# A change to a kernel

A Trainium2 kernel in raw Bass. Each change is traced through the code before it is run; then its result is given, and at the end why.

## The inputs

The reference program's inputs, by name, type and shape:

~~~text
x: float32 [8, 256, 128]
ctx_1024: float32 [8, 256, 128]
g_xattn: float32 [2]
g_ffn: float32 [2]
L0_xattn_igate_w: float32 [8, 384]
L0_xattn_igate_b: float32 [8]
L0_xattn_fgate_w: float32 [8, 384]
L0_xattn_fgate_b: float32 [8]
L0_xattn_ln_scale: float32 [128]
L0_ffn_gate_w: float32 [128, 8]
L0_ffn_w1: float32 [8, 128, 512]
L0_ffn_w3: float32 [8, 128, 512]
L0_ffn_w2: float32 [8, 512, 128]
L1_xattn_Wq: float32 [128, 128]
L1_xattn_bq: float32 [128]
L1_xattn_Wk: float32 [128, 128]
L1_xattn_bk: float32 [128]
L1_xattn_Wv: float32 [128, 128]
L1_xattn_bv: float32 [128]
L1_xattn_We: float32 [8, 128, 128]
L1_xattn_be: float32 [8, 128]
L1_xattn_Wo: float32 [128, 128]
L1_xattn_bo: float32 [128]
L1_ffn_router_weight: float32 [16, 128]
L1_ffn_e_bias: float32 [16]
L1_ffn_gate_w: float32 [16, 64, 128]
L1_ffn_up_w: float32 [16, 64, 128]
L1_ffn_down_w: float32 [16, 128, 64]
L1_ffn_sh_gate_w: float32 [128, 128]
L1_ffn_sh_up_w: float32 [128, 128]
L1_ffn_sh_down_w: float32 [128, 128]
~~~

## The kernel

This version passes the check below. Parts that the changes do not touch are left out, as marked.

~~~python
from contextlib import ExitStack
import concourse.bass as bass
from concourse import mybir
P = 128
B, S, D = 8, 256, 128
T = B * S
NT = T // P
CH = S // P
H0, DH0 = 8, 16
VW = DH0 + 1
BH = B * H0
E0, F0 = 8, 512
FC0 = F0 // P
NBLK = (2 * T + E0 * (P - 1)) // P
NBLK += NBLK % 2
H1, DH1 = 16, 8
HG, HJ = 4, 4
ST = P // HJ
NU = 2 * CH * HG
SM = 3 * DH1
EO = 8
E1, I1, K1 = 16, 64, 4
# ... lines 23 to 25 left out
TT = 512
LN_EPS = 1e-5
NORM_EPS = 1e-6
NEG = -1.0e30
LOWEST = -3.0e38
ROOT_GUESS = 0x5f3759df
ALU = mybir.AluOpType
ACT = mybir.ActivationFunctionType
AX = mybir.AxisListType
# ... lines 35 to 39 left out
def layout(widths):
    at, out = 0, {}
    for name, w in widths:
        out[name] = (at, at + w)
        at += w
    return out, at
CONST, NCONST = layout([
    ("ident", P), ("future", P), ("before", P), ("of_seq", B), ("neg_of_head", H0),
    ("of_head", H0), ("quarter_of_head", H0), ("quarter_block", H0 * VW), ("block_start", NT), ("result_row", NT), ("spare_row", NBLK),
    ("not_first", P), ("block_index", NBLK * E0), ("rev8", E0),
    ("query_lo", 1), ("key_lo", 1), ("expert_cols", (FC1 - 1) * P),
])
PARAM, NPARAM = layout([
    ("gwq", 2 * H0), ("gwk", 2 * H0), ("gwv", 2 * H0), ("gate_b", 2), ("ln_scale", D), ("gates", 4),
    ("router0", E0), ("router1", E1), ("e_bias", E1), ("bq", HG), ("bk", HG), ("bv", D),
    ("wv", D), ("wo", D), ("be", EO), ("bo", D),
])
def rd(ap):
    return ap.bitcast(F32R)
class Chain:
    def __init__(self, eng, sem):
        self.eng, self.sem, self.base, self.n, self.turn, self.per = eng, sem, 0, 0, None, 0
    def enter(self, turn, per):
        self.base, self.n, self.turn, self.per = self.base + self.n, 0, turn, per
    def leave(self, turns):
        assert self.n == self.per, (self.n, self.per)
        self.base, self.n, self.turn = self.base + turns * self.per, 0, None
    def value(self):
        return self.base + self.n if self.turn is None else self.turn * self.per + (self.base + self.n)
    def link(self, ins):
        ins.then_inc(self.sem, 1)
        self.n += 1
        self.eng.wait_ge(self.sem, self.value())
def ge(eng, sem, value):
    if not (isinstance(value, int) and value <= 0):
        eng.wait_ge(sem, value)
def pipelined(eng, n, stages, extra=None, peel=0):
    least, most = min(lag for _, lag in stages), max(lag for _, lag in stages)
    first = most + peel
    def turn(k, parity):
        for stage, lag in stages:
            if not isinstance(k, int) or 0 <= k - lag < n + (stage is extra):
                stage(k - lag, (parity - lag) % 2)
    passes = (n + least - first) // 2
    for k in range(least, first):
        turn(k, k % 2)
    with eng.Fori(0, passes) as it:
        for i in range(2):
            turn(it * 2 + (first + i), (first + i) % 2)
    for k in range(first + 2 * passes, n + most):
        turn(k, k % 2)
def turns(eng, n, ahead, behind, peel, turn):
    first = behind + peel
    passes = (n - ahead - first) // 2
    for k in range(-ahead, first):
        turn(k, k % 2)
    with eng.Fori(0, passes) as it:
        for i in range(2):
            turn(it * 2 + (first + i), (first + i) % 2)
    for k in range(first + 2 * passes, n + behind):
        turn(k, k % 2)
def among(b, n):
    return not isinstance(b, int) or 0 <= b < n
def loads(b, i, units):
    return units * (b // 2 + 1) if isinstance(b, int) else (b - i) * (units // 2) + units
def build(nc, a, scr_x, scr_y, out, stage=9):
    es = ExitStack()
    with es:
        def sb(name, shape, dt=F32, stack=es):
            return stack.enter_context(nc.sbuf_tensor(name, shape, dt))
        def sem(name):
            return es.enter_context(nc.semaphore(name))
        ps = [es.enter_context(nc.psum_tensor(f"bank{i}", [P, 512], F32)) for i in range(4)]
        pw = [es.enter_context(nc.psum_tensor(f"wide{i}", [P, 1024], F32)) for i in range(2)]
        con = sb("con", [P, NCONST])
        par = sb("par", [P, NPARAM])
        x = sb("x", [P, NT, D])
        xn = sb("xn", [P, NT, D])
        xT = sb("xT", [P, T])
        ctxT = sb("ctxT", [P, T])
        st = sb("st", [P, NT, 6])
        lnw = sb("lnw", [P, 8, NT])
        tg = sb("tg", [P, 4])
        ctS = [sb(f"ctS{i}", [P, S]) for i in range(2)]
        before_bf = sb("before_bf", [P, P], BF16)
        ones_bf = sb("ones_bf", [P, P], BF16)
        def C(name):
            return con[:, CONST[name][0]:CONST[name][1]]
        def A(name):
            return par[:, PARAM[name][0]:PARAM[name][1]]
        ffn = ExitStack()
        wh = sb("w13h", [P, 2 * E0 * F0], F32, ffn)
        wl = sb("w13l", [P, 2 * E0 * F0], F32, ffn)
        ml = ExitStack()
        wst = [sb(f"wst{i}", [P, F0], F32, ml) for i in range(2)]
# ... lines 135 to 149 left out
        LS = [sb(f"LS{i}", [P, 3 * P], F32, ml) for i in range(2)]
# ... lines 151 to 258 left out
        s_E = sem("exponent_in_psum")
        s_D = sem("decay_matrix_ready")
        s_S = sem("scores_in_psum")
        s_C = sem("weighted_scores_ready")
        s_ks = sem("decayed_keys_ready")
        s_st = sem("state_in_psum")
        s_stm = sem("state_copied")
        s_I = sem("state_part_in_psum")
        s_It = sem("state_part_scaled")
        s_PV = sem("head_sums_in_psum")
        s_num = sem("head_sums_copied")
        s_w = [sem(f"weights_{i}_loaded") for i in range(2)]
        s_wh = sem("weights_hi_ready")
# ... lines 272 to 361 left out
        def _(sp):
# ... lines 363 to 370 left out
            for b in range(B):
                sp.wait_ge(s_gT, b // 2 + 1)
                for k in range(2):
                    sp.dma_start(g64[b * H0:(b + 1) * H0, k, :],
                                 xn_gates(xn)[k * H0:(k + 1) * H0, b * S:(b + 1) * S]).then_inc(s_g64, 16)
            with sp.Fori(0, B // 2) as it:
                for i in range(2):
                    sp.wait_ge(s_free, it * 2 + (i + 1))
# ... lines 379 to 395 left out
            def load_block(j, i):
                ge(sp, s_T, j - 1)
                sp.dma_start(xg[i][:], scr_x[bass.ds(j * P, P), 0:D]).then_inc(s_xg[i], 16)
            pipelined(sp, NBLK, [(load_block, 0)], peel=2)
# ... lines 400 to 416 left out
            def place(k, i):
                if among(k + 1, B):
                    ge(sp, c_V, k)
                    sp.dma_start(ctS[1 - i][:], a["ctxT"][:, bass.ds((k + 1) * S, S)]).then_inc(c_ct[1 - i], 16)
                    sp.wait_ge(c_ks, k + 2)
                    for j in range(HJ):
                        rows = slice(j * ST, (j + 1) * ST)
                        sp.dma_start(Kd[1 - i][rows, :, j, :], Kn[rows, :, :]).then_inc(c_kd[1 - i], 16)
                ge(sp, c_P2, k * NU)
                if among(k + 1, B):
                    sp.dma_start(Kst[1 - i][:], Kn[:]).then_inc(c_kst[1 - i], 16)
# ... lines 428 to 461 left out
        def inverse_root(dve, v, y, var, half, t):
            v.link(dve.tensor_scalar(t.bitcast(I32), var.bitcast(I32), 1, None, ALU.arith_shift_right))
            v.link(dve.tensor_scalar(y.bitcast(I32), t.bitcast(I32), -1, ROOT_GUESS, ALU.mult, ALU.add))
            v.link(dve.tensor_scalar(half, var, -0.5, None, ALU.mult))
            for _ in range(3):
                v.link(dve.tensor_tensor(t, y, y, ALU.mult))
                v.link(dve.tensor_tensor(t, t, half, ALU.mult))
                v.link(dve.scalar_tensor_tensor(out=y, in0=t, scalar=1.5, in1=y, op0=ALU.add, op1=ALU.mult))
        def ln_apply(dve, dst, src, sem):
            for t in range(NT):
                dve.tensor_scalar(dst[:, t, :], src[:, t, :], lnw[:, 0, t:t + 1], lnw[:, 6, t:t + 1],
                                  ALU.subtract, ALU.mult).then_inc(sem, 1)
        def pick(dve, v, val, eq, sel, top, first, rev, m, n):
            wide = lambda t: t.unsqueeze(2).broadcast_to([P, m, n])
            v.link(dve.tensor_reduce(top, val, AX.X, ALU.max))
            v.link(dve.tensor_tensor(eq, val, wide(top), ALU.is_equal))
            v.link(dve.tensor_tensor(eq, eq, rev.unsqueeze(1).broadcast_to([P, m, n]), ALU.mult))
            v.link(dve.tensor_reduce(first, eq, AX.X, ALU.max))
            v.link(dve.tensor_tensor(sel, eq, wide(first), ALU.is_equal))
            v.link(dve.scalar_tensor_tensor(out=val, in0=sel, scalar=NEG, in1=val, op0=ALU.mult, op1=ALU.add))
        @block.vector
        def _(dve):
# ... lines 484 to 493 left out
            dve.tensor_copy(before_bf[:], C("before")).then_inc(s_bc, 1)
# ... lines 495 to 497 left out
            dve.wait_ge(s_tg, 1)
            dve.tensor_scalar(lnsg[:], A("ln_scale"), tg[:, 0:1], None, ALU.mult).then_inc(s_bc, 1)
            dve.wait_ge(s_bc, 8)
            for i in range(4):
                dve.wait_ge(s_tr, i + 1)
                dve.tensor_copy(xT[:, bass.ts(i, 512)], ps[i][:]).then_inc(s_xT, 1)
            IG, FG, AZ, EZ, L, LF, CS, AA, MM, ONE = range(10)
            g = lambda i: g64[:, i, :]
            dve.memset(g(ONE), 1.0).then_inc(s_v, 1)
            v.n += 1
            dve.wait_ge(s_g64, 16 * 2 * B)
            dve.tensor_scalar(g(FG), g(FG), par[0:BH, PARAM["gate_b"][0] + 1:PARAM["gate_b"][1]], None,
                              ALU.add).then_inc(s_z, 1)
            dve.wait_ge(s_z, 1)
            v.link(dve.tensor_scalar(g(LF), g(FG), 0.0, None, ALU.min))
            dve.wait_ge(s_sp, 1)
            v.link(dve.tensor_tensor(g(LF), g(LF), g(L), ALU.subtract))
            v.link(dve.tensor_tensor_scan(g(CS), g(ONE), g(LF), 0.0, ALU.mult, ALU.add))
            v.link(dve.scalar_tensor_tensor(out=g(AA), in0=g(IG), scalar=par[0:BH, PARAM["gate_b"][0]:PARAM["gate_b"][0] + 1],
                                            in1=g(CS), op0=ALU.add, op1=ALU.subtract))
            v.link(dve.tensor_tensor_scan(g(MM), g(ONE), g(AA), LOWEST, ALU.mult, ALU.max))
            v.link(dve.tensor_scalar(negM[:, 0:1], g64[:, MM, P - 1:P], -1.0, None, ALU.mult))
            dve.tensor_tensor(g(CS), g(CS), g(MM), ALU.add).then_inc(s_aM, 1)
            v.link(dve.tensor_copy(rd(ahl[0:BH, 0:S]), g(AA)))
            v.link(dve.tensor_copy(rd(mhl[0:BH, :]), g(MM)))
            v.link(dve.tensor_tensor(rd(ahl[BH:P, 0:S]), g(AA), ahl[0:BH, 0:S], ALU.subtract))
            v.link(dve.tensor_tensor(rd(mhl[BH:P, :]), g(MM), mhl[0:BH, :], ALU.subtract))
            dve.tensor_tensor(rd(Rm[:]), mhl[:].unsqueeze(1).broadcast_to([P, H0, S]),
                              C("neg_of_head").unsqueeze(2).broadcast_to([P, H0, S]), ALU.mult).then_inc(s_bc, 1)
            dve.wait_ge(s_wps, 4)
            dve.tensor_copy(wT[:], ps[0][:, 0:4 * BH].rearrange("p (c r) -> p c r", r=BH)).then_inc(s_wT, 1)
            dve.wait_ge(s_wT, 1)
            dve.wait_ge(s_va, 16)
            vh = lambda t: t.rearrange("p (h w) -> p h w", w=VW)
            def prepare(it, i):
                b = it * 2 + i
                dve.wait_ge(s_free, it * 2 + (i + 1))
                dve.tensor_scalar(rd(LS[i][:]), ahl[:], con[:, bass.ds(CONST["of_seq"][0] + b, 1)], None,
                                  ALU.mult).then_inc(s_ls, 1)
                dve.tensor_tensor(Ks[i][:].rearrange("p (h d) -> p h d", d=DH0),
                                  vh(vaug[:, b * CH, :])[:, :, 0:DH0],
                                  wT[:, 0, bass.ds(b * H0, H0)].unsqueeze(2).broadcast_to([P, H0, DH0]),
                                  ALU.mult).then_inc(s_ks, 1)
            with dve.Fori(0, B // 2) as it:
                for i in range(2):
                    prepare(it, i)
                for u in range(4):
                    i, c = u // 2, u % 2
                    b = it * 2 + i
                    dve.wait_ge(s_S, it * 4 + (u + 1))
                    dve.wait_ge(s_D, it * 4 + (u + 1))
                    dve.wait_ge(s_PV, it * 4 + (u + 1))
                    dve.tensor_tensor(Cm[u % 2][:], pw[1][:], Dm[u % 2][:], ALU.mult).then_inc(s_C, 1)
                    if c == 0:
                        dve.wait_ge(s_st, it * 2 + (i + 1))
                        dve.tensor_tensor(stm[:], ps[1][:, 0:H0 * VW], C("quarter_block"), ALU.mult).then_inc(s_stm, 1)
                        dve.wait_ge(s_PV, it * 4 + (u + 3))
                        dve.tensor_copy(num[:, b * CH, :], ps[0][:, 0:H0 * VW]).then_inc(s_num, 1)
                    else:
                        dve.wait_ge(s_I, it * 2 + (i + 1))
                        dve.tensor_tensor(vh(tmp[:]), vh(ps[1][:, 256:256 + H0 * VW]),
                                          wT[:, 1, bass.ds(b * H0, H0)].unsqueeze(2).broadcast_to([P, H0, VW]),
                                          ALU.mult).then_inc(s_It, 1)
                        dve.wait_ge(s_It, it * 2 + (i + 1))
                        dve.wait_ge(s_PV, it * 4 + (u + 3))
                        dve.tensor_tensor(num[:, b * CH + 1, :], tmp[:], ps[0][:, 0:H0 * VW], ALU.add).then_inc(s_num, 1)
            dve.wait_ge(s_num, NT)
            n4 = num[:].rearrange("p t (h w) -> p (t h) w", w=VW)
            th = lambda t: t.rearrange("p (b c h) -> p b c h", c=CH, h=H0)
            v.link(dve.tensor_scalar(den[:], n4[:, :, DH0], -1.0, None, ALU.mult))
            v.link(dve.tensor_tensor(den[:], den[:], n4[:, :, DH0], ALU.max))
            v.link(dve.tensor_tensor(th(den[:]), th(den[:]), wT[:, 2:4, :].rearrange("p c (b h) -> p b c h", h=H0), ALU.max))
            v.link(dve.tensor_scalar(den[:], den[:], NORM_EPS, None, ALU.add))
            v.link(dve.reciprocal(den[:], den[:]))
            v.link(dve.tensor_tensor(xn[:].rearrange("p t (h d) -> p (t h) d", d=DH0), n4[:, :, 0:DH0],
                                     den[:].unsqueeze(2).broadcast_to([P, NT * H0, DH0]), ALU.mult))
            ln_stats(dve, v, xn)
            ln_apply(dve, xn, xn, s_v)
            v.n += NT
            dve.wait_ge(s_v, v.value())
            v.link(dve.tensor_tensor(xn[:], xn[:], lnsg[:].unsqueeze(1).broadcast_to([P, NT, D]), ALU.mult))
            dve.tensor_tensor(x[:], x[:], xn[:], ALU.add).then_inc(s_x1, 1)
            dve.wait_ge(s_x1, 1)
            if stage == 1:
                return
            dve.wait_ge(s_wl, 2 + 2 * E0)
            dve.wait_ge(s_clr, 16)
            ln_stats(dve, v, x)
            ln_apply(dve, xn, x, s_xn)
            te = lambda t: t.rearrange("p (t e) -> p t e", e=E0)
            tile1 = lambda t: t.unsqueeze(2).broadcast_to([P, NT, E0])
            pr, eq, s1, s2, tc, inc, pos, one = (rt[:, i, :] for i in range(8))
            dve.memset(one, 1.0).then_inc(s_v, 1)
            v.n += 1
            dve.wait_ge(s_lg, 1)
            lg = pw[0][:, 0:NT * E0]
            v.link(dve.tensor_reduce(sm[:, 0, :], te(lg), AX.X, ALU.max))
            dve.tensor_tensor(te(pr), te(lg), tile1(sm[:, 0, :]), ALU.subtract).then_inc(s_lx, 1)
            dve.wait_ge(s_ex, 1)
            v.link(dve.tensor_reduce(sm[:, 0, :], te(eq), AX.X, ALU.add))
            v.link(dve.reciprocal(sm[:, 1, :], sm[:, 0, :]))
            v.link(dve.tensor_tensor(te(pr), te(eq), tile1(sm[:, 1, :]), ALU.mult))
            pick(dve, v, te(pr), te(eq), te(s1), sm[:, 2, :], sm[:, 4, :], C("rev8"), NT, E0)
            pick(dve, v, te(pr), te(eq), te(s2), sm[:, 3, :], sm[:, 4, :], C("rev8"), NT, E0)
            dve.tensor_tensor(routed[:], s1, s2, ALU.add).then_inc(s_ro, 1)
            v.link(dve.tensor_tensor(sm[:, 4, :], sm[:, 2, :], sm[:, 3, :], ALU.add))
            v.link(dve.reciprocal(sm[:, 5, :], sm[:, 4, :]))
            v.link(dve.tensor_scalar(sm[:, 5, :], sm[:, 5, :], tg[:, 1:2], None, ALU.mult))
            for k in range(2):
                v.link(dve.tensor_tensor(xa[k][:, :, D + 1], sm[:, 2 + k, :], sm[:, 5, :], ALU.mult))
# ... lines 608 to 631 left out
            def split_tokens(j, i):
                dve.wait_ge(s_T, j + 1)
                ge(dve, s_U, j - 1)
                dve.tensor_copy(rd(xgh[i][:]), ps[0][:, 0:P]).then_inc(s_xp, 1)
                dve.wait_ge(s_xp, j * 2 + 1)
                dve.tensor_tensor(rd(xgl[i][:]), ps[0][:, 0:P], xgh[i][:], ALU.subtract).then_inc(s_xp, 1)
            def hidden(j, i):
                dve.wait_ge(s_U, j + 1)
                dve.wait_ge(s_sg, j + 1)
                ge(dve, s_H, j - 1)
                dve.tensor_tensor(hb[i][:], sg[i][:], pw[1][:, i * F0:(i + 1) * F0], ALU.mult).then_inc(s_hb, 1)
            def block_out(j, i):
                dve.wait_ge(s_Y, j + 1)
                if isinstance(j, int):
                    ge(dve, s_ys[i], 16 * (j // 2))
                else:
                    dve.wait_ge(s_ys[i], (j - i) * 8)
                dve.tensor_copy(row[i][:], rows[:, bass.ds(j, 1)])
                dve.tensor_copy(wt[i][:], dw[:, bass.ds(j, 1), 1]).then_inc(s_rw, 1)
                dve.wait_ge(s_rw, j + 1)
                dve.tensor_scalar(yb[i][:], ps[3][:, 0:P], wt[i][:], None, ALU.mult).then_inc(s_yb, 1)
# ... lines 653 to 691 left out
            def take_max(b, n):
                c, g, half = n // 8, n // 2 % 4, n % 2
                dve.wait_ge(c_P1, b * NU + (n + 1))
                h = g * HJ + half * 2
                dve.tensor_reduce(mx[:, c, h:h + 2], pw[0][:, half * 512:(half + 1) * 512]
                                  .rearrange("p (j t) -> p j t", t=S), AX.X, ALU.max).then_inc(c_R, 1)
            def split_max(b):
                dve.wait_ge(c_R, b * NU + NU)
                ge(dve, c_MT, b)
                col = lambda k: mp[:].rearrange("p c g (j r) -> p c (g j) r", r=ST)[:, :, :, SM + k]
                dve.tensor_scalar(rd(col(0)), mx[:], -1.0, None, ALU.mult).then_inc(c_mp, 1)
                dve.wait_ge(c_mp, b * 2 + 1)
                dve.scalar_tensor_tensor(out=rd(col(1)), in0=mx[:], scalar=-1.0, in1=col(0),
                                         op0=ALU.mult, op1=ALU.subtract).then_inc(c_mp, 1)
            def add_values(b, i):
                dve.wait_ge(c_V, b + 1)
                ge(dve, c_PV, (b - 1) * HG)
                dve.tensor_tensor(vp[i][:, :, :, 0:DH1],
                                  ps[0][:, 0:CH * D].rearrange("p (c h d) -> p c h d", h=H1, d=DH1),
                                  A("bv").rearrange("p (h d) -> p h d", d=DH1).unsqueeze(1).broadcast_to([P, CH, H1, DH1]),
                                  ALU.add).then_inc(c_vp, 1)
            def add_max(b, i):
                dve.wait_ge(c_MT, b + 1)
                dve.wait_ge(c_qs, b + 1)
                ge(dve, c_qd, b * 64)
                for k in range(2):
                    dve.tensor_tensor(rd(Q2[:, 2 * k:2 * k + 2, :]), Qs[i][:, 2 * k:2 * k + 2, :],
                                      ps[k][:].rearrange("p (g s) -> p g s", s=S), ALU.add).then_inc(c_q2, 1)
            def normalize(b, i):
                dve.wait_ge(c_OT, b + 1)
                for c in range(CH):
                    o = ps[2 + c][:].rearrange("p (h r) -> p h r", r=ST)
                    dve.reciprocal(rec[:, c, :], o[:, :, DH1]).then_inc(c_rec, 1)
                dve.wait_ge(c_rec, b * 2 + 2)
                ge(dve, c_nT, b)
                for c in range(CH):
                    o = ps[2 + c][:].rearrange("p (h r) -> p h r", r=ST)
                    dve.tensor_tensor(on[:, c, :].rearrange("p (h d) -> p h d", d=DH1), o[:, :, 0:DH1],
                                      rec[:, c, :].unsqueeze(2).broadcast_to([P, H1, DH1]), ALU.mult).then_inc(c_on, 1)
            def residual3(b, i):
                dve.wait_ge(c_Y, b + 1)
                dve.tensor_tensor(x[:, bass.ds(b * CH, CH), :], x[:, bass.ds(b * CH, CH), :],
                                  ps[3][:, 0:CH * D].rearrange("p (c d) -> p c d", d=D), ALU.add).then_inc(s_x3, 1)
# ... lines 735 to 760 left out
            SC, SB, ACC = (r1[:, i, :] for i in range(3))
# ... lines 762 to 769 left out
            W = [r4[:, i, :] for i in range(12)]
# ... lines 771 to 804 left out
            for i in range(4):
                dve.wait_ge(d_cT, i + 1)
                dve.tensor_copy(rd(cT[0:2 * E1, i * 512:(i + 1) * 512]), ps[i][0:2 * E1, :]).then_inc(d_cc, 1)
            with dve.Fori(0, T // TT // 2) as it:
                for k in range(2):
                    for c in range(FC1):
# ... lines 811 to 830 left out
        def _(act):
# ... lines 832 to 837 left out
            IG, FG, AZ, EZ, L, LF, CS, AA, MM, ONE = range(10)
# ... lines 839 to 846 left out
            act.activation(t64[:, P:2 * P], g64[:, MM, P:S], ACT.Exp, bias=g64[:, MM, P - 1:P], scale=-1.0)\
               .then_inc(s_t64, 1)
            with act.Fori(0, B // 2) as it:
                for u in range(4):
                    if u % 2 == 0:
# ... lines 852 to 855 left out
                    act.wait_ge(s_C, it * 4 + (u + 1))
                    act.activation(Dm[u % 2][:], pw[0][:], ACT.Exp).then_inc(s_D, 1)
                    act.wait_ge(s_w[u % 2], it * 32 + (16 * (u // 2 + 1)))
                    act.activation(rd(wh[:, bass.ds((it * 4 + u) * F0, F0)]), wst[u % 2][:], ACT.Copy)\
# ... lines 860 to 870 left out
            def silu(j, i):
                act.wait_ge(s_G, j + 1)
                ge(act, s_hb, j - 1)
                act.activation(sg[i][:], pw[0][:, i * F0:(i + 1) * F0], ACT.Silu).then_inc(s_sg, 1)
            def copy_hidden(j, i):
                act.wait_ge(s_H, j + 1)
                ge(act, s_Y, j - 1)
                act.activation(hT[i][:], ps[1 + i][:], ACT.Copy).then_inc(s_hT, 1)
            pipelined(act, NBLK, [(silu, 0), (copy_hidden, 1)], peel=2)
            if stage == 2:
                return
            def exponentials(b, n):
                g, c, half = n // 4, n // 2 % 2, n % 2
                act.wait_ge(c_P2, b * NU + (n + 1))
                if n % 4 == 0:
                    ge(act, c_PV, b * HG + (g - 1))
                act.activation(et3[g % 2][c][:, 2 * half:2 * half + 2, :],
                               pw[1][:, half * 512:(half + 1) * 512].rearrange("p (j s) -> p j s", s=S), ACT.Exp)\
                    .then_inc(c_X, 1)
            def copy_sums(b, k):
                act.wait_ge(c_PV, b * HG + (2 * k + 2))
                if k == 0:
                    ge(act, c_OT, b)
                act.activation(o32[:, 2 * k:2 * k + 2, :], ps[2 + k][:].rearrange("p (g s) -> p g s", s=S), ACT.Copy)\
                    .then_inc(c_O, 1)
            def copy_keys(b):
                act.wait_ge(c_K, b + 1)
                ge(act, c_ks, b)
                for g in range(HG):
                    act.activation(k32[:, g, :], ps[g // 2][:, g % 2 * S:(g % 2 + 1) * S], ACT.Identity,
                                   bias=A("bk")[:, g:g + 1]).then_inc(c_k32, 1)
            def round_keys(b):
                act.wait_ge(c_k32, b * HG + HG)
                act.activation(rd(khi[:]), k32[:], ACT.Copy, scale=C("key_lo")).then_inc(c_khi, 1)
            def copy_queries(b, g):
                if g == 0:
                    act.wait_ge(c_Q, b + 1)
                    ge(act, c_qs, b)
                act.activation(q32[:, g, :], ps[g // 2][:, g % 2 * S:(g % 2 + 1) * S], ACT.Identity,
                               bias=bqs[:, g:g + 1], scale=float(DH1) ** -0.5).then_inc(c_q32, 1)
            def round_queries(b):
                act.wait_ge(c_q32, b * HG + HG)
                act.activation(rd(qhi[:]), q32[:], ACT.Copy, scale=C("query_lo")).then_inc(c_qhi, 1)
            def copy_turned(b):
                act.wait_ge(c_nT, b + 1)
                ge(act, c_Y, b)
                act.activation(onT[:], ps[2][:, 0:CH * P].rearrange("p (c s) -> p c s", s=P), ACT.Copy)\
                    .then_inc(c_nc, 1)
            def attend(k, i):
                if among(k + 1, B):
                    copy_keys(k + 1)
                if isinstance(k, int) and k < 0:
                    for q in range(4):
                        act.wait_ge(s_tr, 9 + q)
                        act.activation(xT[:, q * 512:(q + 1) * 512], wide[q], ACT.Copy).then_inc(s_xT, 1)
                for n in range(NU):
                    if among(k - 1, B):
                        exponentials(k - 1, n)
                    if n == 1 and among(k - 2, B):
                        copy_turned(k - 2)
                    if n == 2 and among(k + 1, B):
                        round_keys(k + 1)
                    if 4 <= n < 4 + HG and among(k + 1, B):
                        copy_queries(k + 1, n - 4)
                    if n == 9 and among(k + 1, B):
                        round_queries(k + 1)
                    if n == 11 and among(k - 1, B):
                        copy_sums(k - 1, 0)
                if among(k - 1, B):
                    copy_sums(k - 1, 1)
            act.wait_ge(c_wc, 2)
            turns(act, B, 1, 2, 1, attend)
            if stage == 3:
                return
            act.wait_ge(s_x3, B)
            for i in range(4):
                act.wait_ge(s_tr, 13 + i)
                act.activation(xT[:, i * 512:(i + 1) * 512], ps[i][:], ACT.Copy).then_inc(s_xT, 1)
            act.wait_ge(d_w, 32)
            for k in range(2):
                at = slice(k * FC1 * P, (k + 1) * FC1 * P)
                act.activation(rd(guh[:, at]), graw[:, at], ACT.Copy).then_inc(d_wh, 1)
            act.wait_ge(d_lg, 1)
            act.activation(r1[:, 0, :], pw[0][:, 0:NT * E1], ACT.Exp, scale=-1.0).then_inc(d_sg, 1)
            with act.Fori(0, T // TT // 2) as it:
                for n in range(2 * FC1):
                    act.wait_ge(d_G, it * (2 * FC1) + (n + 1))
                    act.wait_ge(d_h1, it * (2 * FC1) + (n + 1))
                    act.activation(sg1[n % 2][:], pw[0][:, n % 2 * TT:(n % 2 + 1) * TT], ACT.Silu).then_inc(d_sl, 1)
        @block.gpsimd
        def _(pool):
            pool.sem_inc(s_free, 2)
            pool.sem_inc(s_PV, 2)
            pool.sem_inc(s_C, 2)
            pool.sem_inc(s_wl, 2)
            pool.wait_ge(s_xT, 4)
            with pool.Fori(0, B // 2) as it:
                for i in range(2):
                    b = it * 2 + i
                    pool.wait_ge(s_free, it * 2 + (i + 1))
                    pool.tensor_tensor(Qm[i][:], xT[:, bass.ds(b * S, S)].unsqueeze(1).broadcast_to([P, H0, S]),
                                       C("quarter_of_head").unsqueeze(2).broadcast_to([P, H0, S]), ALU.mult)\
                        .then_inc(s_qm, 1)
                    for u in (2 * i, 2 * i + 1):
                        pool.wait_ge(s_wh, it * 4 + (u + 1))
                        at = bass.ds((it * 4 + u) * F0, F0)
                        pool.tensor_tensor(rd(wl[:, at]), wst[u % 2][:], wh[:, at], ALU.subtract).then_inc(s_wl, 1)
            if stage == 1:
                return
            pool.wait_ge(s_clr, 16)
            for k in range(2):
                pool.wait_ge(s_sl, k + 1)
                pool.wait_ge(s_xa, k + 1)
                for t in range(NT):
                    pool.indirect_dma_start(out=scr_x, out_offset=bass.IndirectOffsetOnAxis(slot[:, k, t:t + 1], axis=0),
                                            in_=xa[k][:, t, :], in_offset=None).then_inc(s_sc, 16)
            def store_block(j, i):
                pool.wait_ge(s_yb, j + 1)
                pool.sem_inc(s_seen, 1)
                pool.indirect_dma_start(out=scr_y, out_offset=bass.IndirectOffsetOnAxis(row[i][:], axis=0),
                                        in_=yb[i][:], in_offset=None).then_inc(s_ys[i], 16)
            pipelined(pool, NBLK, [(store_block, 0)])
            if stage == 2:
                return
            for i in range(2):
                pool.wait_ge(s_ys[i], 16 * (NBLK // 2))
            for t in (Kd[0], Qd, Kd[1]):
                pool.memset(t[:], 0.0).then_inc(c_zk, 1)
            def split(k, i):
                if not among(k + 1, B):
                    return
                pool.wait_ge(c_khi, k + 2)
                if among(k, B):
                    pool.wait_ge(c_kd[i], loads(k, i, 64))
                    pool.wait_ge(c_kst[i], loads(k, i, 16))
                pool.tensor_tensor(rd(Kn[:]), k32[:], khi[:], ALU.subtract).then_inc(c_ks, 1)
                pool.wait_ge(c_qhi, k + 2)
                ge(pool, c_q2, k * 2)
                pool.tensor_tensor(rd(Qs[1 - i][:]), q32[:], qhi[:], ALU.subtract).then_inc(c_qs, 1)
            turns(pool, B, 1, 0, 3, split)
            if stage == 3:
                return
            pool.sem_inc(d_Y, 2)
            pool.sem_inc(d_h1, 2)
            pool.sem_inc(d_h, 2)
            for k in range(2):
                at = slice(k * FC1 * P, (k + 1) * FC1 * P)
                pool.wait_ge(d_wh, k + 1)
                pool.tensor_tensor(rd(gul[:, at]), graw[:, at], guh[:, at], ALU.subtract).then_inc(d_wl, 1)
        @block.tensor
        def _(pe):
            def turn_xn(use, banks):
                for i in range(4):
                    pe.wait_ge(s_xn, use * NT + 4 * (i + 1))
                    for k in range(4):
                        ins = pe.transpose(banks[i][:, k * P:(k + 1) * P], xn[:, 4 * i + k, :], C("ident"))
                    ins.then_inc(s_tr, 1)
            pe.wait_ge(s_con, 16)
            turn_xn(0, ps)
            pe.wait_ge(s_ctx, 16)
            pe.wait_ge(s_bc, 8)
            for i in range(4):
                pe.wait_ge(s_xT, i + 1)
                pe.matmul(wide[i][0:2 * H0, :], A("gwq"), xT[:, i * 512:(i + 1) * 512], start=True, stop=False)
                pe.matmul(wide[i][0:2 * H0, :], gwc[:], ctxT[:, i * 512:(i + 1) * 512], start=False, stop=True)\
                    .then_inc(s_gps, 1)
            pe.wait_ge(s_t64, 3)
            for k in range(4):
                pe.transpose(ps[0][:, k * BH:(k + 1) * BH], t64[:, k * P:(k + 1) * P], C("ident")[0:BH, 0:BH])\
                    .then_inc(s_wps, 1)
            pe.wait_ge(s_bc, 9)
            pe.wait_ge(s_wT, 1)
            pe.wait_ge(s_gT, 4)
            def exponent(it, u):
                i, c = u // 2, u % 2
                if c == 0:
                    pe.wait_ge(s_ls, it * 2 + (i + 1))
                if u:
                    pe.wait_ge(s_D, it * 4 + u)
                for half in range(2):
                    o = pw[0][:, half * 512:(half + 1) * 512]
                    hs = slice(4 * half, 4 * half + 4)
                    pe.matmul(o, ident_bf[:], future_bf[:], start=True, stop=False)
                    pe.matmul(o, rd(LS[i][:, 2 * P:]), rd(Rm[:, hs, c * P:(c + 1) * P]), start=False, stop=False)
                    ins = pe.matmul(o, rd(LS[i][:, c * P:(c + 1) * P]), rd(dlt[:, hs, :]), start=False, stop=True)
                ins.then_inc(s_E, 1)
            with pe.Fori(0, B // 2) as it:
                exponent(it, 0)
                for u in range(4):
                    i, c = u // 2, u % 2
                    b = it * 2 + i
                    if c == 0:
                        pe.wait_ge(s_ct[i], it * 16 + 16)
                        pe.wait_ge(s_qm, it * 2 + (i + 1))
                    for half in range(2):
                        ins = pe.matmul(pw[1][:, half * 512:(half + 1) * 512], ctS[i][:, c * P:(c + 1) * P],
                                        Qm[i][:, 4 * half:4 * half + 4, c * P:(c + 1) * P], start=True, stop=True)
                    ins.then_inc(s_S, 1)
                    if c == 0:
                        pe.wait_ge(s_ks, it * 2 + (i + 1))
                        if i:
                            pe.wait_ge(s_It, it * 2 + 1)
                        pe.matmul(ps[1][:, 0:H0 * VW], Ks[i][:], vaug[:, b * CH, :], start=True, stop=True)\
                            .then_inc(s_st, 1)
                    if u < 3:
                        exponent(it, u + 1)
                    if c == 1:
                        pe.wait_ge(s_stm, it * 2 + (i + 1))
                        pe.wait_ge(s_qS, it * 2 + (i + 1))
                        pe.matmul(ps[1][:, 256:256 + H0 * VW], qS[i][:], stm[:], start=True, stop=True)\
                            .then_inc(s_I, 1)
                    pe.wait_ge(s_C, it * 4 + (u + 3))
                    if u:
                        pe.wait_ge(s_num, it * 4 + u)
                    for h in range(H0):
                        ins = pe.matmul(ps[0][:, h * VW:(h + 1) * VW], Cm[u % 2][:, h * P:(h + 1) * P],
                                        vaug[:, b * CH + c, h * VW:(h + 1) * VW], start=True, stop=True)
                    ins.then_inc(s_PV, 1)
                    if c == 1:
                        pe.matmul(ps[3][0:32, 0:2], ones_bf[:, 0:32], ones_bf[:, 0:2], start=True, stop=True)\
                            .then_inc(s_free, 1)
                pe.wait_ge(s_num, it * 4 + 4)
            if stage == 1:
                return
            turn_xn(1, ps)
            for t in range(NT):
                if t % 4 == 0:
                    pe.wait_ge(s_xT, 5 + t // 4)
                ins = pe.matmul(pw[0][:, t * E0:(t + 1) * E0], xT[:, t * P:(t + 1) * P], A("router0"),
                                start=True, stop=True)
            ins.then_inc(s_lg, 1)
            pe.wait_ge(s_ro, 1)
            pe.matmul(ps[0][:, 0:P], before_bf[:], routed[:], start=True, stop=True)
            pe.matmul(ps[0][:, P:2 * P], ones_bf[:], routed[:], start=True, stop=True).then_inc(s_rk, 1)
            pe.wait_ge(s_be, 1)
            pe.wait_ge(s_w2, 16)
            pe.wait_ge(s_wl, 2 + 2 * E0)
            def tokens(j, i):
                ge(pe, s_xp, j * 2)
                if isinstance(j, int):
                    pe.wait_ge(s_xg[i], 16 * (j // 2 + 1))
                else:
                    pe.wait_ge(s_xg[i], (j - i) * 8 + 16)
                pe.transpose(ps[0][:, 0:P], xg[i][:], C("ident")).then_inc(s_T, 1)
            def up(j, i):
                at = pe.value_load(boff[0:1, bass.ds(j, 1)], min_val=0, max_val=(E0 - 1) * F0)
                pe.wait_ge(s_xp, j * 2 + 2)
                for bank, m, free, ready in ((pw[0], 0, s_sg, s_G), (pw[1], 1, s_hb, s_U)):
                    o = bank[:, i * F0:(i + 1) * F0]
                    ge(pe, free, j - 1)
                    hi, lo = (w[:, bass.ds(at + m * E0 * F0, F0)] for w in (wh, wl))
                    pe.matmul(o, rd(xgh[i][:]), rd(hi), start=True, stop=False)
                    pe.matmul(o, rd(xgh[i][:]), rd(lo), start=False, stop=False)
                    pe.matmul(o, rd(xgl[i][:]), rd(hi), start=False, stop=True).then_inc(ready, 1)
            def turn_hidden(j, i):
                pe.wait_ge(s_hb, j + 1)
                ge(pe, s_hT, j - 1)
                for c in range(FC0):
                    ins = pe.transpose(ps[1 + i][:, c * P:(c + 1) * P], hb[i][:, c * P:(c + 1) * P], C("ident"))
                ins.then_inc(s_H, 1)
            def down(j, i):
                at = pe.value_load(boff[0:1, bass.ds(j, 1)], min_val=0, max_val=(E0 - 1) * F0)
                pe.wait_ge(s_hT, j + 1)
                ge(pe, s_yb, j)
                for c in range(FC0):
                    ins = pe.matmul(ps[3][:, 0:P], hT[i][:, c * P:(c + 1) * P], w2[:, bass.ds(at + c * D, D)],
                                    start=(c == 0), stop=(c == FC0 - 1))
                ins.then_inc(s_Y, 1)
# ... lines 1139 to 1142 left out
            pe.wait_ge(c_wa, 1)
            pe.matmul(ps[0][:, 0:P], wem[:], A("wo"), start=True, stop=True)
            pe.matmul(ps[0][:, P:2 * P], bemb[:], A("wo"), start=True, stop=True).then_inc(c_wp, 1)
            pe.wait_ge(c_wc, 2)
            def scores_for_max(b, i, n):
                c, g, half = n // 8, n // 2 % 4, n % 2
                if n == 0:
                    pe.wait_ge(c_qs, b + 1)
                    pe.wait_ge(c_kd[i], loads(b, i, 64))
                ge(pe, c_R, b * NU + (n - 1) if n else (b - 1) * NU + (NU - 1))
                pe.matmul(pw[0][:, half * 512:(half + 1) * 512], rd(Qs[i][:, g, c * P:(c + 1) * P]),
                          rd(Kd[i][:, g, 2 * half:2 * half + 2, :]), start=True, stop=True).then_inc(c_P1, 1)
            def scores_less_max(b, i, n):
                g, c, half = n // 4, n // 2 % 2, n % 2
                if n == 0:
                    pe.wait_ge(c_qd, b * 64 + 64)
                    pe.wait_ge(c_kst[i], loads(b, i, 16))
                ge(pe, c_X, b * NU + (n - 1) if n else (b - 1) * NU + (NU - 1))
                pe.matmul(pw[1][:, half * 512:(half + 1) * 512], rd(Kst[i][:, g, c * P:(c + 1) * P]),
                          rd(Qd[:, g, 2 * half:2 * half + 2, :]), start=True, stop=True).then_inc(c_P2, 1)
            def weighted_sums(b, i, g):
                pe.wait_ge(c_X, b * NU + (4 * g + 4))
                if g == 0:
                    pe.wait_ge(c_vp, b + 1)
                    ge(pe, c_nc, b)
                if g == 2:
                    ge(pe, s_x3, b)
                for c in range(CH):
                    for j in range(HJ):
                        ins = pe.matmul(ps[2 + g // 2][j * ST:(j + 1) * ST, g % 2 * S:(g % 2 + 1) * S],
                                        vp[i][:, c, HJ * g + j, :], et3[g % 2][c][:, j, :],
                                        start=(c == 0), stop=(c == CH - 1), skip_group_check=True)
                ins.then_inc(c_PV, 1)
            def keys(b):
                ge(pe, c_q2, (b - 1) * 2)
                for g in range(HG):
                    ins = pe.matmul(ps[g // 2][:, g % 2 * S:(g % 2 + 1) * S], wks[:, g * P:(g + 1) * P],
                                    ctxT[:, bass.ds(b * S, S)], start=True, stop=True)
                ins.then_inc(c_K, 1)
            def queries(b):
                pe.wait_ge(c_k32, b * HG + HG)
                for g in range(HG):
                    ins = pe.matmul(ps[g // 2][:, g % 2 * S:(g % 2 + 1) * S], wqs[:, g * P:(g + 1) * P],
                                    xT[:, bass.ds(b * S, S)], start=True, stop=True)
                ins.then_inc(c_Q, 1)
            def values(b, i):
                pe.wait_ge(c_ct[i], loads(b, i, 16))
                pe.wait_ge(c_q32, min(b + 2, B) * HG if isinstance(b, int) else b * HG + 2 * HG)
                for c in range(CH):
                    ins = pe.matmul(ps[0][:, c * D:(c + 1) * D], ctS[i][:, c * P:(c + 1) * P], A("wv"),
                                    start=True, stop=True)
                ins.then_inc(c_V, 1)
            def max_rows(b):
                pe.wait_ge(c_mp, b * 2 + 2)
                pe.wait_ge(c_vp, b + 1)
                for g in range(HG):
                    for c in range(CH):
                        at = g % 2 * S + c * P
                        ins = pe.transpose(ps[g // 2][:, at:at + P], mp[:, c, g, :], C("ident"))
                ins.then_inc(c_MT, 1)
            def turn_sums(b):
                pe.wait_ge(c_O, b * 2 + 2)
                for c in range(CH):
                    for g in range(HG):
                        ins = pe.transpose(ps[2 + c][:, g * P:(g + 1) * P], o32[:, g, c * P:(c + 1) * P], C("ident"))
                ins.then_inc(c_OT, 1)
            def turn_attention(b):
                pe.wait_ge(c_on, b * 2 + 2)
                for c in range(CH):
                    ins = pe.transpose(ps[2][:, c * P:(c + 1) * P], on[:, c, :], C("ident"))
                ins.then_inc(c_nT, 1)
            def attention_out(b):
                pe.wait_ge(c_nc, b + 1)
                for c in range(CH):
                    ins = pe.matmul(ps[3][:, c * D:(c + 1) * D], onT[:, c, :], wc[:], start=True, stop=True)
                ins.then_inc(c_Y, 1)
            def attend(k, i):
# ... lines 1220 to 1249 left out
            for t in range(NT):
                if t % 4 == 0:
                    pe.wait_ge(s_xT, 13 + t // 4)
                ins = pe.matmul(pw[0][:, t * E1:(t + 1) * E1], xT[:, t * P:(t + 1) * P], A("router1"),
                                start=True, stop=True)
            ins.then_inc(d_lg, 1)
            pe.wait_ge(d_cm, 1)
# ... lines 1257 to 1264 left out
            def hidden_units(it, k, c):
# ... lines 1266 to 1268 left out
                for m, (bank, free, ready) in enumerate(((pw[0], d_sl, d_G), (pw[1], d_h1, d_U))):
                    if n >= 2:
                        pe.wait_ge(free, it * (2 * FC1) + (n - 1 + 2 * m))
                    f = slice((m * FC1 + c) * P, (m * FC1 + c + 1) * P)
                    pe.matmul(bank[:, half], rd(guh[:, f]), rd(xTh[:, t]), start=True, stop=False)
                    pe.matmul(bank[:, half], rd(gul[:, f]), rd(xTh[:, t]), start=False, stop=False)
                    ins = pe.matmul(bank[:, half], rd(guh[:, f]), rd(xTl[:, t]), start=False, stop=True)
                    if m == 0:
                        ins.then_inc(ready, 1)
                if c < FC1 - 1:
                    ins.then_inc(d_Us, 1)
                    pe.wait_ge(d_h, it * (2 * (FC1 - 1)) + (k * (FC1 - 1) + c + 1))
                    ins = pe.matmul(ps[c % 2][:], rd(ecol[:, c * P:(c + 1) * P]), rd(cT[:, t]), start=True, stop=True)
                ins.then_inc(ready, 1)
            def down2(it, k):
                pe.wait_ge(d_h1, it * (2 * FC1) + (k * FC1 + FC1 + 2))
                pe.wait_ge(d_h, it * (2 * (FC1 - 1)) + ((k + 1) * (FC1 - 1) + 2))
                for q in range(TT // P):
                    for c in range(FC1):
                        ins = pe.matmul(ps[2 + k][:, q * D:(q + 1) * D], hT1[k][:, c, q * P:(q + 1) * P], dn[:, c, :],
                                        start=(c == 0), stop=(c == FC1 - 1))
                ins.then_inc(d_Y, 1)
            with pe.Fori(0, T // TT // 2) as it:
                for c in range(FC1):
                    hidden_units(it, 0, c)
# ... lines 1294 to 1298 left out
def xn_gates(xn):
    return xn[0:2 * H0, :, :].rearrange("p t d -> p (t d)")
def kernel(**inputs):
    import numpy as np
    import concourse.bacc as bacc
    from concourse.bass_utils import run_bass_kernel_spmd as run
    nc = bacc.Bacc("TRN2", target_bir_lowering=False, num_devices=1)
    arrays = lay_out(np, {k: np.asarray(v) for k, v in inputs.items()})
    aps = {}
    for name, arr in arrays.items():
        aps[name] = nc.dram_tensor("in_" + name, arr.shape, mybir.dt.from_np(arr.dtype), kind="ExternalInput").ap()
    out = nc.dram_tensor("out", (P, NT * D), F32, kind="ExternalOutput").ap()
    scr_x = nc.dram_tensor("scratch_x", (NBLK * P, D + 2), F32).ap()
    scr_y = nc.dram_tensor("scratch_y", (1 + 2 * T + NBLK * P, D), F32).ap()
# ... lines 1313 to 1316 left out
def lay_out(np, v):
    f = np.float32
    def tiles(t):
        return t.reshape(NT, P, D).transpose(1, 0, 2)
# ... lines 1321 to 1351 left out
    q["gate_b"][:BH, 0] = np.tile(v["L0_xattn_igate_b"], B)
    q["gate_b"][:BH, 1] = np.tile(v["L0_xattn_fgate_b"], B)
# ... lines 1354 to 1393 left out
~~~

## The check

Each version is built for the chip and then run in the instruction-level simulator with its race detector on. The run must end, and the outputs must be finite and agree with the reference within bounds. A version can fail by a data race, a semaphore race, a deadlock, NaN or inf, wrong values, a read of memory that it has not written, or a refusal by the build. The simulator fills memory that was never written with NaN and refuses most reads of bytes that still belong to an earlier tile.

## Change 1, to the kernel above

~~~diff
--- before.py
+++ after.py
@@ -88,6 +88,10 @@
             turn(it * 2 + (first + i), (first + i) % 2)
     for k in range(first + 2 * passes, n + most):
         turn(k, k % 2)
+def loop_pairs(eng, pair):
+    with eng.Fori(0, B // 2 - 1) as it:
+        pair(it, False)
+    pair(B // 2 - 1, True)
 def turns(eng, n, ahead, behind, peel, turn):
     first = behind + peel
     passes = (n - ahead - first) // 2
@@ -538,9 +542,7 @@
                                   vh(vaug[:, b * CH, :])[:, :, 0:DH0],
                                   wT[:, 0, bass.ds(b * H0, H0)].unsqueeze(2).broadcast_to([P, H0, DH0]),
                                   ALU.mult).then_inc(s_ks, 1)
-            with dve.Fori(0, B // 2) as it:
-                for i in range(2):
-                    prepare(it, i)
+            def pair(it, last):
                 for u in range(4):
                     i, c = u // 2, u % 2
                     b = it * 2 + i
@@ -561,7 +563,12 @@
                         dve.wait_ge(s_It, it * 2 + (i + 1))
                         dve.wait_ge(s_PV, it * 4 + (u + 3))
                         dve.tensor_tensor(num[:, b * CH + 1, :], tmp[:], ps[0][:, 0:H0 * VW], ALU.add).then_inc(s_num, 1)
-            dve.wait_ge(s_num, NT)
+                        if not last:
+                            prepare(it + 1, i)
+            for i in range(2):
+                prepare(0, i)
+            loop_pairs(dve, pair)
+            dve.wait_ge(s_num, NT + 1)
             n4 = num[:].rearrange("p t (h w) -> p (t h) w", w=VW)
             th = lambda t: t.rearrange("p (b c h) -> p b c h", c=CH, h=H0)
             v.link(dve.tensor_scalar(den[:], n4[:, :, DH0], -1.0, None, ALU.mult))
@@ -961,6 +968,7 @@
         def _(pool):
             pool.sem_inc(s_free, 2)
             pool.sem_inc(s_PV, 2)
+            pool.sem_inc(s_num, 1)
             pool.sem_inc(s_C, 2)
             pool.sem_inc(s_wl, 2)
             pool.wait_ge(s_xT, 4)
@@ -1045,8 +1053,7 @@
                 i, c = u // 2, u % 2
                 if c == 0:
                     pe.wait_ge(s_ls, it * 2 + (i + 1))
-                if u:
-                    pe.wait_ge(s_D, it * 4 + u)
+                ge(pe, s_D, it * 4 + u)
                 for half in range(2):
                     o = pw[0][:, half * 512:(half + 1) * 512]
                     hs = slice(4 * half, 4 * half + 4)
@@ -1054,8 +1061,7 @@
                     pe.matmul(o, rd(LS[i][:, 2 * P:]), rd(Rm[:, hs, c * P:(c + 1) * P]), start=False, stop=False)
                     ins = pe.matmul(o, rd(LS[i][:, c * P:(c + 1) * P]), rd(dlt[:, hs, :]), start=False, stop=True)
                 ins.then_inc(s_E, 1)
-            with pe.Fori(0, B // 2) as it:
-                exponent(it, 0)
+            def pair(it, last):
                 for u in range(4):
                     i, c = u // 2, u % 2
                     b = it * 2 + i
@@ -1074,14 +1080,15 @@
                             .then_inc(s_st, 1)
                     if u < 3:
                         exponent(it, u + 1)
+                    elif not last:
+                        exponent(it + 1, 0)
                     if c == 1:
                         pe.wait_ge(s_stm, it * 2 + (i + 1))
                         pe.wait_ge(s_qS, it * 2 + (i + 1))
                         pe.matmul(ps[1][:, 256:256 + H0 * VW], qS[i][:], stm[:], start=True, stop=True)\
                             .then_inc(s_I, 1)
                     pe.wait_ge(s_C, it * 4 + (u + 3))
-                    if u:
-                        pe.wait_ge(s_num, it * 4 + u)
+                    pe.wait_ge(s_num, it * 4 + (u + 1))
                     for h in range(H0):
                         ins = pe.matmul(ps[0][:, h * VW:(h + 1) * VW], Cm[u % 2][:, h * P:(h + 1) * P],
                                         vaug[:, b * CH + c, h * VW:(h + 1) * VW], start=True, stop=True)
@@ -1089,7 +1096,9 @@
                     if c == 1:
                         pe.matmul(ps[3][0:32, 0:2], ones_bf[:, 0:32], ones_bf[:, 0:2], start=True, stop=True)\
                             .then_inc(s_free, 1)
-                pe.wait_ge(s_num, it * 4 + 4)
+            exponent(0, 0)
+            loop_pairs(pe, pair)
+            pe.wait_ge(s_num, NT + 1)
             if stage == 1:
                 return
             turn_xn(1, ps)
~~~

### Trace

1. The diff, hunk by hunk.
   - `loop_pairs` is new: a `Fori(0, 3)` calling `pair(it, False)`, then `pair(3, True)`.
   - DVE: `prepare` leaves the head of the loop. `pair` calls `prepare(it + 1, i)` at the end of each c = 1 step. It touches LS, Ks, `s_ls`, `s_ks`, `s_free`.
   - DVE: `prepare(0, 0)` and `prepare(0, 1)` come first. The final wait becomes `s_num >= NT + 1`.
   - Pool: `pool.sem_inc(s_num, 1)`.
   - PE `exponent`: `if u` becomes `ge(pe, s_D, it * 4 + u)`. It touches `pw[0]`.
   - PE loop: `exponent(it + 1, 0)` moves into u = 3, and the `s_num` wait before the head sums becomes unconditional at `it * 4 + (u + 1)`.
   - PE: `pe.wait_ge(s_num, it * 4 + 4)` at the end of each pair is removed. One `s_num >= NT + 1` follows the loop.

2. Trip counts. B // 2 = 4, so `it` takes 0, 1, 2 as a register and then 3 as an integer. `prepare` runs for pair 0 up front and for pairs 1, 2, 3 from trips 0, 1, 2; the `last` call adds none. `exponent(0, 0)` runs up front, and `exponent(it + 1, 0)` runs on trips 0 to 2. Each engine therefore handles all 8 sequences once. `ge` skips an integer 0, so `exponent(0, 0)` does not wait on `s_D`.

3. `s_num` arithmetic. Pool adds 1 and DVE adds 16, for a total of 17 = NT + 1, so both final waits can be met. PE's first wait is for 1. Could a DVE increment meet it instead of Pool's? DVE's first increment needs `s_PV >= 3`; Pool supplies 2 and the third comes from PE's first head sums, which sit behind that wait. Only Pool's increment can meet it. At it = 1, u = 0 the wait is for 5, meaning Pool's 1 and four DVE copies, so `ps[0]` has been read before pair 1 writes it. The left-out SP and ACT lines might also wait on `s_num`; that cannot be seen.

4. Can the moved `exponent(it + 1, 0)` deadlock? On trip 0, PE at u = 3 waits `s_ls >= 3`. DVE supplies it in `prepare(1, 0)` after its u = 1 work, which waits `s_free >= 3`: Pool's 2 plus PE's increment at the end of u = 1. PE has passed that point. PE also waits `s_D >= 4`, ACT's fourth Dm, whose input `exponent(0, 3)` was issued at u = 2. ACT's wait there is `s_C >= 4`, which is Pool's 2 and DVE's first two products. Everything needed lies earlier, so no cycle appears. `prepare(1, 1)` waits `s_free >= 4`, given by PE after the u = 3 sums, and PE needs nothing from it until `exponent(1, 2)`.

5. LS and Ks reuse. `prepare(1, 0)` overwrites `LS[0]` and `Ks[0]` after `s_free >= 3`. The increment is on a PE matmul issued after exponents 0 and 1 and after the state matmul of sequence 0. The Trainium skill's TensorE page says that matmuls complete in program order, so those reads are done. `LS[1]` and `Ks[1]` wait for `s_free >= 4`, behind exponents 2 and 3 and the state matmul of sequence 1. `exponent(1, 0)` uses `LS[0]` only, so it does not touch the bytes that `prepare(1, 1)` writes.

6. `pw[0]` and `pw[1]` across the boundary. `exponent(1, 0)` writes `pw[0]` after `s_D >= 4`, so ACT has finished its fourth read. The scores of pair 1, u = 0 write `pw[1]`. DVE's last read of it is the u = 3 product, which raises `s_C` to 6, and PE waited `s_C >= 0 + 3 + 3 = 6` before the u = 3 head sums. That line replaces the removed wait for `pw[1]`.

7. What else did the removed `pe.wait_ge(s_num, it * 4 + 4)` hold back? Bank `ps[1]` has two uses: the state matmul writes columns 0:136 and the state-part matmul writes 256:392 (H0 * VW = 136). That is 544 bytes from byte 0 and 544 from byte 1024, both in one 2 KiB bank. DVE reads the first for `stm` and the second for `tmp`.
   - Inside a pair, `if i: pe.wait_ge(s_It, it * 2 + 1)` keeps the state matmul of i = 1 behind DVE's `tmp` read of i = 0.
   - For i = 0 there is no such wait. In the old code the end-of-pair `s_num` wait covered it, because DVE's u = 3 copy follows its own `s_It` wait.

8. Run the boundary from trip 0 to trip 1. DVE at u = 3 does the product (`s_C` = 6), waits `s_I >= 2`, reads `ps[1][:, 256:392]` into `tmp` (`s_It` = 2), waits `s_PV >= 6`, then copies num (`s_num` = 5). PE at u = 3 issues the state-part matmul (`s_I` = 2), waits `s_C >= 6` and `s_num >= 4`, issues the sums and the `s_free` matmul, and enters pair 1. At u = 0 it waits `s_ct[0] >= 32` and `s_qm >= 3`, writes scores, waits `s_ks >= 3`, and writes `ps[1][:, 0:136]`.

9. Does any of those waits imply that the `tmp` read is over?
   - `s_C >= 6` is raised by the DVE instruction before that read.
   - `s_num >= 4` is Pool's 1 and the copies of u = 0, 1, 2. The copy that follows the read makes 5, which PE asks for only before the head sums of pair 1, u = 0, after the state matmul.
   - `s_ks >= 3` is `prepare(1, 0)`, now done after u = 1, hence before the read. In the old code it came after u = 3, so this path has gone too.
   - `s_qm >= 3` is Pool behind `s_free >= 3` and its u = 0..3 weight splits (`s_wh`), which follow ACT's u = 3 copy; the printed ACT waits there are `s_C >= 4` and a weight load.
   - `s_ct[0]` comes from SP, whose printed wait is `s_free >= 3`; the rest of that loop is left out.
   - `s_D >= 4` precedes DVE's u = 3 product.
   No printed line orders the read before the write. `s_stm >= 2`, awaited by PE at u = 3, protects the columns 0:136 of the earlier state, but not this access.

10. Is it a conflict although the columns differ? The Trainium skill's PSUM page says that a TensorE write and a VectorE access to one bank and quadrant at once collide even at disjoint columns, are not arbitrated, and should be guarded by bank. Both operands span all 128 partitions, so every quadrant is shared. The values themselves would be right if timing happened to separate them: the head sums and score matmuls lie between, and the read is short. That spacing is no ordering for a race detector.

11. The remaining boundary places. `ps[0]` is closed by `s_num >= 5` before the sums. After the loop, `s_num >= 17` precedes `turn_xn(1, ps)`, so the last `tmp` read is over before `ps[1]` is reused. `prepare(it + 1, i)` uses the same operand forms as before with a shifted index; its largest b is 7, so its slices stay in range.

12. Weighing. The counts balance, nothing waits in a circle, and buffer reuse is guarded except in bank `ps[1]`. There the state matmul that opens pairs 1, 2 and 3 is unordered against DVE's `tmp` read closing the pair before. The forecast is a race reported as a PSUM bank conflict at the first boundary. The remaining doubt is whether a left-out SP or ACT wait happens to order the two.

Verdict before the run: it fails with a data race (chance of passing: 9 in 100).

### Result

The version failed with a data race.

~~~text
PsumBankConflict: PSUM bank conflict (core 0): PE WRITE(bank1) and the earlier DVE READ(bank1) both use PSUM bank 1, partitions 0-31, and nothing orders them: the earlier instruction is DVE instruction #96 and engine PE is only synchronized with DVE instructions through #95.
Prior Instruction I-572 : DVE TensorTensor out=[dt.float32@tmp_set:[[136, 128], [1, 136]]] in=[dt.float32@bank1_set+256:[[512, 128], [1, 136]], dt.float32@wT_set:R[DVE_tmp_579][[256, 128], [1, 8], [0, 17]]] op=AluOpType.mult  update:S[state_part_scaled]++1
Current Instruction I-3163 :  PE Matmult out=[dt.float32@bank1_set:[[512, 128], [1, 136]]] in=[dt.float32@vaug_set:R[PE_tmp_3161][[2176, 128], [1, 136]], dt.float32@Ks0_set:[[128, 128], [1, 128]]] start_tensor_calc=True stop_tensor_calc=True tile_size=(128, 128) tile_position=(0, 0)  update:S[state_in_psum]++1
~~~

## Trying a fix

Step 9 found it: DVE I-572 is the tmp read of bank1+256, PE I-3163 the Ks0 state matmul; PE is ordered only through #95, not #96. Before that matmul PE must await the previous pair's last num copy, s_num at it * 4 + 1, which Pool's increment keeps positive.

~~~diff
--- before.py
+++ after.py
@@ -1077,4 +1077,6 @@
                         if i:
                             pe.wait_ge(s_It, it * 2 + 1)
+                        else:
+                            pe.wait_ge(s_num, it * 4 + 1)
                         pe.matmul(ps[1][:, 0:H0 * VW], Ks[i][:], vaug[:, b * CH, :], start=True, stop=True)\
                             .then_inc(s_st, 1)
~~~

At pair 1 the wait is for 5, raised by the copy that follows DVE's s_It wait, so the tmp read is over. That copy needs s_PV >= 6, already issued by PE, so no cycle forms; pair 0 needs only Pool's 1. The next s_num increment depends on later head sums. The i = 1 matmul keeps its own wait. The moved exponent stays across the boundary. What remains is an ordering that left-out SP or ACT lines took from the removed wait. Chance of passing: 87 in 100.

The patched version passed the check.

The run confirms that the added wait orders the `tmp` read before the next pair's state matmul, with no deadlock; the patched version was not run on a chip. It cures the fault but orders more than needed: `s_It` marks the read's end, while `s_num` also holds PE for the copy after it. The overlap of that copy with the state matmul and `exponent(it, 1)` is given up, and the later u = 0 wait is now redundant.

## Why change 1 failed

The rule, from the message and the Trainium skill's PSUM page, is that two engines on one bank and quadrant need ordering, even at disjoint columns.

Before the change, the end-of-pair wait `pe.wait_ge(s_num, it * 4 + 4)` gave it for i = 0, since DVE's u = 3 copy follows its `s_It` wait. PE's waits on `s_ls` and `s_ks` gave it as well, because DVE ran the next pair's `prepare` after that copy. The change took away both orderings: it removed the first wait, and it moved the `prepare` call for i = 0 ahead of the `tmp` read.

On a chip, the skill says an overlap raises `PSUM_COLLISION` and gives wrong data. Whether these two would overlap in time was not run.

The trace in hindsight. Steps 7 to 9 decided it, and they hold: bank, engines and operands match the message.

Step 9 rested partly on left-out SP and ACT lines; the result settles that none of them orders this pair. Step 3's doubt about unseen waits on `s_num`, and step 4's finding of no deadlock, are settled for this check by the patched version, which passed with those lines unchanged.

To carry over. When a loop is pipelined across its back edge, and a wait is removed or the instruction that raises its semaphore is moved earlier, list the PSUM accesses that the old order kept apart. Check each pair of accesses by different engines that now meet across the trips, by bank and quadrant rather than by column.
